# A change to a kernel

A Trainium2 kernel in raw Bass. Each change is traced through the code before it is run; then its result is given, and at the end why.

## The kernel

This version passes the check below. Parts that the changes do not touch are left out, as marked.

~~~python
from collections import namedtuple
from contextlib import ExitStack, contextmanager
import concourse.bass as bass
from concourse import mybir
ALU = mybir.AluOpType
ACT = mybir.ActivationFunctionType
F32 = mybir.dt.float32
F16 = mybir.dt.float16
I32 = mybir.dt.int32
I16 = mybir.dt.int16
AX = mybir.AxisListType
RADD = bass.bass_isa.ReduceOp.add
RMAX = bass.bass_isa.ReduceOp.max
P = 128
D = 512
DC = D // P
N = 2048
T = N // P
B = 4
GT = 512
G = N // GT
TG = GT // P
F = 2048
FC = F // P
H = 16
HD = D // H
# ... lines 27 to 29 left out
ROUND = 12582912.0
# ... lines 31 to 35 left out
class Steps:
    def __init__(self, engine, sem):
        self.engine, self.sem, self.base, self.n = engine, sem, 0, 0
    def done(self, instruction):
        self.n += 1
        instruction.then_inc(self.sem, 1)
        self.engine.wait_ge(self.sem, self.base + self.n)
    def later(self, instruction):
        self.n += 1
        instruction.then_inc(self.sem, 1)
    def catch_up(self):
        self.engine.wait_ge(self.sem, self.base + self.n)
    @contextmanager
    def loop(self, count, per):
        base, n = self.base, self.n
        with self.engine.Fori(0, count) as i:
            self.base, self.n = base + n + i * per, 0
            yield i
            assert self.n == per, self.n
        self.base, self.n = base, n + count * per
@contextmanager
def stage(k, *names):
    k.blocks += 1
    sems = [k.nc.alloc_semaphore(f"{n}_{k.blocks}") for n in names]
    with ExitStack() as ctx:
        k.stages += 1
        class Stage(namedtuple("Semaphores", names)):
            pass
        s = Stage(*sems)
        s.sb = lambda name, shape, dt: ctx.enter_context(k.nc.sbuf_tensor(f"s{k.stages}_{name}", shape, dt))
        s.block = ctx.enter_context(k.nc.Block())
        yield s
    k.nc.clear_and_free_semaphores(sems)
    k.nc.all_engine_barrier()
@contextmanager
def memory(k):
    with ExitStack() as ctx:
        k.stages += 1
        yield lambda name, shape, dt: ctx.enter_context(k.nc.sbuf_tensor(f"m{k.stages}_{name}", shape, dt))
def cols(i, n):
    return slice(i * n, (i + 1) * n)
# ... lines 77 to 115 left out
    R = 4
# ... lines 117 to 273 left out
def ternary_weights(k, w, out, scale, floor, add):
    rows, width = w.shape
    R, C = rows // P, width // P
    count = float(rows * width)
    SLAB = 2048
    S = R * width // SLAB
    with stage(k, *(f"slab{j}_loaded" for j in range(S)), "vsteps", "sum_ready", "total_ready", "slab_ready", "turned", "copied") as s:
        loaded = s[:S]
# ... lines 282 to 288 left out
        sums = s.sb("sums", [P, 1], F32)
        half = s.sb("half", [P, 2], F32)
        blocks = [(r, c) for r in range(R) for c in range(C)]
        BANK = 8
# ... lines 293 to 417 left out
        rows, width = w.shape
# ... lines 419 to 438 left out
def quantised_heads(k, src, w, bias, scale, sq=None, ints=None, parts=None):
# ... lines 440 to 448 left out
        inv = s.sb("inv", [P, H], F32)
# ... lines 450 to 526 left out
def quantised_values(k, cT, w, bias, values, sv):
    with stage(k, "bias_loaded", "vsteps", "projected", "biased", "numbers_ready", "turned", "copied") as s:
# ... lines 529 to 531 left out
        inv = s.sb("inv", [P, DC], F32)
# ... lines 533 to 558 left out
        def _(act):
            act.wait_ge(s.bias_loaded, 16)
            for n in range(DC * G):
                o, g = n // G, n % G
                act.wait_ge(s.projected, n + 1)
                act.activation(vT[:, o, cols(g, GT)], k.ps[:, n % 4, :], ACT.Identity,
                               bias=bias_c[:, o:o + 1]).then_inc(s.biased, 1)
# ... lines 566 to 583 left out
def attention_quantised(k, qT, sq, kT, values, o):
    LN255 = 5.541263545158426
    HALF = N // 2
    R = 3
    NT = H * T
    HEADS = H // R * R
    assert T % R == H % R == 1 and (NT - 4) % (2 * R) == 0
    with stage(k, "loaded0", "loaded1", "loaded2", "padded", "scored", "shift_ready", "exp_ready", "vsteps", "psteps",
               "values_ready", "turned", "half0_copied", "half1_copied", "mixed", "evacuated") as s:
        loaded = (s.loaded0, s.loaded1, s.loaded2)
        qs = s.sb("qs", [P, R, N], F16)
        ks = s.sb("ks", [P, R, N], F16)
        prob = s.sb("prob", [P, R, N], I16)
        probT = s.sb("probT", [P, R, T, P], F16)
        hv = s.sb("hv", [P, R, T, HD], F16)
        top2 = s.sb("top2", [P, 2], F32)
        ntop = s.sb("ntop", [P, 1], F32)
        shift = s.sb("shift", [P, R], F32)
        z = s.sb("z", [P, 2, NT], F32)
        sums = s.sb("sums", [P, NT], F32)
# ... lines 604 to 620 left out
        def _(pool):
# ... lines 622 to 626 left out
            def head_values(head):
                if head >= R:
                    pool.wait_ge(s.mixed, T * (head - R + 1))
                pool.tensor_copy(hv[:, head % R, :, :], values[:, :, cols(head, HD)]).then_inc(s.values_ready, 1)
# ... lines 631 to 641 left out
        def _(pe):
            def score(u, half, hb, t):
                for m in range(2):
                    j = pe.matmul(pair(u, half)[:, m, :], qs[:, hb, bass.ds(t * P, P)],
                                  ks[:, hb, cols(2 * half + m, 512)], start=True, stop=True)
                j.then_inc(s.scored, 1)
# ... lines 648 to 652 left out
            def mix(n, u, hb):
                pe.wait_ge(s.half0_copied, n + 2)
                pe.wait_ge(s.half1_copied, n + 1)
                for m in range(T):
                    j = pe.matmul(output, probT[:, u, m, :], hv[:, hb, m, :],
                                  start=(m == 0), stop=(m == T - 1))
                j.then_inc(s.mixed, 1)
# ... lines 660 to 701 left out
        def _(act):
            act.preload_act_table(ACT.Exp)
            def exp(n, u, half):
                act.activation(prob[:, u, cols(half, HALF)], pair(u, half).rearrange("p m n -> p (m n)"), ACT.Exp,
                               bias=shift[:, u:u + 1], scale=sq[:, bass.ds(n, 1)],
                               accum_out=z[:, half, bass.ds(n, 1)]).then_inc(s.exp_ready, 1)
            def copy(n, u):
                act.wait_ge(s.turned, 2 * n + 2)
                act.activation(probT[:, u, 8:16, :].rearrange("p m n -> p (m n)"), turned(1, I16),
                               ACT.Copy).then_inc(s.half1_copied, 1)
# ... lines 712 to 725 left out
        def _(dve):
# ... lines 727 to 739 left out
            def copy(n, u):
                dve.wait_ge(s.turned, 2 * n + 1)
                dve.tensor_copy(probT[:, u, 0:8, :].rearrange("p m n -> p (m n)"), turned(0, I16)
                                ).then_inc(s.half0_copied, 1)
# ... lines 744 to 802 left out
def quantised_rows(k, out, step, floor):
    R = 4
    with stage(k, "vsteps", "stats_ready", "var_ready", "rstd_ready", "numbers_ready", "turned", "copied") as s:
# ... lines 806 to 810 left out
        inv = s.sb("inv", [P, R], F32)
# ... lines 812 to 851 left out
def bit_ffn(k, xT, step, w, scale, gate):
    FW = 512
    NF = F // FW
    with stage(k, "lnw_loaded", "power_ready", "vsteps", "scales_ready", "ug_ready", "silu_ready", "hid_ready", "square_ready",
# ... lines 856 to 861 left out
        shifted = s.sb("shifted", [P, F], F32)
# ... lines 863 to 874 left out
        inv = s.sb("inv", [P, 1], F32)
# ... lines 876 to 958 left out
        def _(dve):
# ... lines 960 to 968 left out
            def step_of(t, u, more):
# ... lines 970 to 974 left out
                for f in range(NF):
# ... lines 976 to 989 left out
                    if f >= 2:
# ... lines 991 to 993 left out
                        last = dve.tensor_scalar(numbers[:, u, half], shifted[:, half], ROUND, None, ALU.subtract)
# ... lines 995 to 1007 left out
def transposed_projection(k, src, wT, bias, parts):
    with stage(k, "bias_loaded", "projected", "biased", "hi_ready", "lo_ready") as s:
# ... lines 1010 to 1027 left out
        def _(act):
            act.wait_ge(s.bias_loaded, 16)
            with act.Fori(0, G) as g:
                for o in range(DC):
                    act.wait_ge(s.lo_ready, DC * g)
                    act.wait_ge(s.projected, DC * g + o + 1)
                    act.activation(rows[:, o, :], k.ps[:, o, :], ACT.Identity,
                                   bias=bias_c[:, o:o + 1]).then_inc(s.biased, 1)
# ... lines 1036 to 1075 left out
    for r, (lq, lk) in enumerate(STACK):
        sp.dma_start(qs[cols(r, HD), b, :], qT[cols(a, HD), lq, c, :]).then_inc(loaded[b], 16)
        sp.dma_start(ks[cols(r, HD), b, :], kT[cols(a, HD), lk, c, :]).then_inc(loaded[b], 16)
def load_stacks(sp, s, loaded, qs, ks, qT, kT, per_head):
    for head in range(H):
        load_stack(sp, s, loaded, qs, ks, qT, kT, per_head, head)
def attention_clipped(k, qT, kT, values):
    SCALE = float(HD) ** -0.5
    S = D
    KT = S // P
    with stage(k, "even_loaded", "odd_loaded", "mask_loaded", "mask_ready", "scored", "clipped", "exp_ready", "mixed", "vsteps",
               "values_ready", "ones_ready",
               "sums_ready", "num_ready", "inverted", "divided", "hi_ready", "lo_ready", "even_stored", "odd_stored") as s:
        loaded = (s.even_loaded, s.odd_loaded)
        stored = (s.even_stored, s.odd_stored)
        qs = s.sb("qs", [P, 2, N], F16)
        ks = s.sb("ks", [P, 2, N], F16)
        hv = s.sb("hv", [P, 2, T, 2 * HD], F32)
# ... lines 1094 to 1097 left out
        prob = s.sb("prob", [P, 2, KT, S], F32)
        num = s.sb("num", [P, 2, S], F32)
        sums = s.sb("sums", [P, 2, S], F32)
        inv = s.sb("inv", [P, 2, S], F32)
# ... lines 1102 to 1121 left out
        def _(pe):
            pe.nop().then_inc(s.mixed, 2)
            def item(head, a, b, following):
                n = B * head + b
                for t in range(KT):
                    pe.wait_ge(s.clipped, KT * n + t + 1)
                    if following is not None:
                        score(*following, t)
                    if t == 0:
                        pe.wait_ge(s.num_ready, n + 1)
                    pe.wait_ge(s.exp_ready, KT * n + t + 1)
                    j = pe.matmul(k.ps[0:2 * HD, 4 + b % 2, :], hv[:, a, b * KT + t, :], prob[:, b % 2, t, :],
                                  start=(t == 0), stop=(t == KT - 1))
                j.then_inc(s.mixed, 1)
            def score(a, b, t):
                pe.matmul(k.ps[:, t, :], ks[:, a, b * S + t * P:b * S + (t + 1) * P],
                          qs[:, a, b * S:(b + 1) * S], start=True, stop=True).then_inc(s.scored, 1)
# ... lines 1139 to 1153 left out
        def _(act):
# ... lines 1155 to 1157 left out
            def exps(n, b):
                for t in range(KT):
                    act.wait_ge(s.clipped, KT * n + t + 1)
                    act.activation(prob[:, b % 2, t, :], prob[:, b % 2, t, :], ACT.Exp,
                                   bias=mbias[:, b * KT + t:b * KT + t + 1],
                                   scale=mscale[:, b * KT + t:b * KT + t + 1]).then_inc(s.exp_ready, 1)
            def numerator(head, parity, b):
                if b == 0:
                    act.wait_ge(s.divided, head + 1)
                act.wait_ge(s.sums_ready, B * head + b + 1)
                act.activation(num[cols(b, HD), parity, :], k.ps[0:HD, 4 + b % 2, :], ACT.Copy
                               ).then_inc(s.num_ready, 1)
# ... lines 1170 to 1173 left out
            def one_head(head, parity, parts_free=None, last=False):
                for b in range(B):
                    numerator(head, parity, b)
                    if not last or b < 2:
                        exps(B * head + b + 2, (b + 2) % B)
                    if b == 1 and parts_free is not None:
                        hi(head - 2, parity, parts_free)
# ... lines 1181 to 1194 left out
        def _(pool):
# ... lines 1196 to 1198 left out
            def head_values(head):
                if head >= 2:
                    pool.wait_ge(s.mixed, B * (head - 1) + 2)
                pool.tensor_copy(hv[:, head % 2, :, 0:HD], values[:, :, head, :]).then_inc(s.values_ready, 1)
            def divide(head):
                pool.wait_ge(s.num_ready, B * (head + 1) + 2)
                pool.wait_ge(s.inverted, B * (head + 1))
                if head:
                    pool.wait_ge(s.lo_ready, head)
                pool.tensor_tensor(out[:], num[:, head % 2, :], inv[:, head % 2, :], ALU.mult).then_inc(s.divided, 1)
# ... lines 1209 to 1223 left out
        def _(dve):
# ... lines 1225 to 1233 left out
            def gather(n, b, parity):
                v.catch_up()
                dve.wait_ge(s.mixed, n + 3)
                dve.tensor_copy(sums[cols(b, HD), parity, :], k.ps[HD:2 * HD, 4 + b % 2, :]).then_inc(s.sums_ready, 1)
            def invert(quarter, parity):
                v.later(dve.reciprocal(inv[:, parity, cols(quarter, P)], sums[:, parity, cols(quarter, P)]))
# ... lines 1240 to 1271 left out
def project_normalise_add(k, src, wT, gate):
    R = 4
    with stage(k, "loaded", "scaled", "beta_added", "projected", "biased", "vsteps", "var_ready", "rstd_ready",
# ... lines 1275 to 1288 left out
        def _(sp):
            sp.dma_start(rs[:], k.i.L2_xattn_residual_scale.partition_broadcast(P)).then_inc(s.loaded, 16)
            sp.dma_start(bo[:], k.i.L2_xattn_bo.partition_broadcast(P)).then_inc(s.loaded, 16)
            sp.dma_start(gamma[:], k.i.L2_xattn_ln_gamma.partition_broadcast(P)).then_inc(s.loaded, 16)
            sp.dma_start(beta[:], k.i.L2_xattn_ln_beta.partition_broadcast(P)).then_inc(s.loaded, 16)
# ... lines 1294 to 1304 left out
        def _(act):
            act.wait_ge(s.loaded, 64)
            act.activation(gamma[:], gamma[:], ACT.Copy, scale=k.gate[:, gate:gate + 1]).then_inc(s.scaled, 1)
            act.activation(beta[:], beta[:], ACT.Copy, scale=k.gate[:, gate:gate + 1]).then_inc(s.scaled, 1)
        @s.block.gpsimd
        def _(pool):
            pool.memset(power[:], -0.5).then_inc(s.scaled, 1)
            pool.wait_ge(s.scaled, 3)
            for t in range(T):
                pool.tensor_tensor(k.x[:, t, :], k.x[:, t, :], beta[:], ALU.add).then_inc(s.beta_added, 1)
# ... lines 1315 to 1321 left out
        def _(dve):
            v = Steps(dve, s.vsteps)
            dve.wait_ge(s.loaded, 64)
            v.done(dve.tensor_scalar(rs[:], rs[:], 0.0, 0.3, ALU.max, ALU.min))
            v.done(dve.tensor_tensor(rs2[:], rs[:], rs[:], ALU.mult))
            for i in range(T // R):
                for u in range(R):
                    dve.wait_ge(s.projected, R * i + u + 1)
                    dve.tensor_tensor(delta[:, u, :], k.ps[:, u, :], bo[:], ALU.add).then_inc(s.biased, 1)
# ... lines 1331 to 1335 left out
                dve.tensor_scalar(var[:], mv[:, :, 1], rs2[:, 0:1], LN_EPS, ALU.mult, ALU.add).then_inc(s.var_ready, 1)
# ... lines 1337 to 1355 left out
def quantised_weights(k, w, out, scale, kind):
    rows, width = w.shape
    R, C = rows // P, width // P
    SLAB = 2048
    S = R * width // SLAB
    BANK = 8
    with stage(k, *(f"slab{j}_loaded" for j in range(S)), "vsteps", "max_ready", "total_ready", "slab_ready", "turned", "copied") as s:
        loaded = s[:S]
# ... lines 1364 to 1369 left out
        inv = s.sb("inv", [P, R], F32)
        blocks = [(r, c) for r in range(R) for c in range(C)]
        @s.block.sync
        def _(sp):
            for j in range(S):
                per = SLAB // width if width < SLAB else 1
                sp.dma_start(nat[:, cols(j, SLAB)].rearrange("p (r c) -> p r c", r=per),
                             w.rearrange("(r p) c -> p r c", p=P)[:, cols(j, per), :]).then_inc(loaded[j], 16)
# ... lines 1378 to 1383 left out
        def _(dve):
            v = Steps(dve, s.vsteps)
            if kind == "fp8":
                for j in range(S):
                    dve.wait_ge(loaded[j], 16)
                    v.done(dve.tensor_reduce(part[:, j:j + 1], nat[:, cols(j, SLAB)], AX.X, ALU.max,
                                             apply_absolute_value=True))
                dve.tensor_reduce(top[:], part[:], AX.X, ALU.max).then_inc(s.max_ready, 1)
                tensor_scale(k, v, dve, s, top, total[:], scale, inv[:, 0:1])
            else:
                for j in range(S):
                    dve.wait_ge(loaded[j], 16)
# ... lines 1396 to 1399 left out
            for j in range(S):
                y = nat[:, cols(j, SLAB)]
                if kind == "fp8":
                    v.done(dve.tensor_scalar(y, y, inv[:, 0:1], None, ALU.mult))
                    fp8_round(v, dve, y, bits[:])
                    dve.tensor_tensor(numbers[:, cols(j, SLAB)], y, bits[:], ALU.subtract).then_inc(s.slab_ready, 1)
                    v.catch_up()
                    dve.wait_ge(s.slab_ready, j + 1)
                else:
# ... lines 1409 to 1411 left out
                    dve.tensor_scalar(numbers[:], nat[:], ROUND, None, ALU.subtract).then_inc(s.slab_ready, 1)
        @s.block.tensor
        def _(pe):
            for b in range(0, len(blocks), BANK):
                pe.wait_ge(s.slab_ready, -(-(b + BANK) * P // SLAB))
                if b >= 4 * BANK:
                    pe.wait_ge(s.copied, b // BANK - 3)
# ... lines 1419 to 1422 left out
        def _(act):
            for b in range(0, len(blocks), BANK):
                act.wait_ge(s.turned, b // BANK + 1)
                r, c = blocks[b]
                bank = k.ps16[:, b // BANK % 4, :]
                if C >= BANK:
                    act.activation(out[:, c:c + BANK, cols(r, P)], bank.rearrange("p (c n) -> p c n", n=P),
                                   ACT.Copy).then_inc(s.copied, 1)
                else:
                    act.activation(out[:, :, r * P:(r + BANK // C) * P].rearrange("p c (r n) -> p r c n", n=P),
                                   bank.rearrange("p (r c n) -> p r c n", c=C, n=P),
                                   ACT.Copy).then_inc(s.copied, 1)
def fp8_rows(k, out, scale):
    R = 4
    with stage(k, "vsteps", "stats_ready", "var_ready", "rstd_ready", "max_ready", "total_ready", "numbers_ready",
# ... lines 1438 to 1445 left out
        inv = s.sb("inv", [P, 1], F32)
# ... lines 1447 to 1453 left out
        def _(dve):
# ... lines 1455 to 1461 left out
            dve.tensor_reduce(top[:], amax[:], AX.X, ALU.max).then_inc(s.max_ready, 1)
# ... lines 1463 to 1475 left out
        def _(pe):
            with pe.Fori(0, T // R) as i:
                for u in range(R):
                    pe.wait_ge(s.numbers_ready, R * i + u + 1)
                    pe.wait_ge(s.copied, R * i)
                    for c in range(DC):
                        j = pe.transpose(k.ps16[:, u, cols(c, P)], numbers[:, u, cols(c, P)], k.ident[:])
                    j.then_inc(s.turned, 1)
        @s.block.scalar
        def _(act):
            with act.Fori(0, T // R) as i:
                for u in range(R):
                    act.wait_ge(s.turned, R * i + u + 1)
                    act.activation(out[:, :, bass.ds((R * i + u) * P, P)],
                                   k.ps16[:, u, 0:D].rearrange("p (c n) -> p c n", c=DC),
                                   ACT.Copy).then_inc(s.copied, 1)
def fp8_ffn(k, xT, wfc, wproj, sx, sfc, sproj, gate):
    with stage(k, "vsteps", "first_ready", "first_used", "max_ready", "total_ready", "scale_ready", "root_ready",
# ... lines 1494 to 1496 left out
        tops = s.sb("tops", [P, G * FC], F32)
# ... lines 1498 to 1510 left out
        def _(pe):
            def up(g, n, bank):
                for c in range(DC):
                    i = pe.matmul(k.ps[:, bank, :], wfc[:, c, cols(n, P)], xT[:, c, bass.ds(g * GT, GT)],
# ... lines 1515 to 1550 left out
        def _(pool):
# ... lines 1552 to 1559 left out
            with pool.Fori(0, G) as g:
                for n in range(FC):
                    pool.wait_ge(s.hid_ready, FC * g + max(n - A + 1, 0))
                    pool.wait_ge(s.magic_ready, FC * g + n + 1)
                    pool.tensor_tensor(summed[:, n % A, :], y[:, n % A, :], bits[:, n % A, :],
                                       ALU.add).then_inc(s.sum_ready, 1)
        @s.block.vector
        def _(dve):
            v = Steps(dve, s.vsteps)
            with dve.Fori(0, G) as g:
                for n in range(FC):
                    dve.wait_ge(s.first_ready, FC * g + n + 1)
                    dve.tensor_reduce(tops[:, bass.ds(g * FC + n, 1)], k.ps[:, n % 8, :], AX.X,
                                      ALU.max).then_inc(s.first_used, 1)
            dve.wait_ge(s.first_used, G * FC)
            v.done(dve.tensor_reduce(top[:], tops[:], AX.X, ALU.max))
            dve.tensor_scalar(top[:], top[:], 0.0, None, ALU.max).then_inc(s.max_ready, 1)
            v.done(dve.tensor_tensor(sxw[:], sx, sfc, ALU.mult))
            v.done(dve.tensor_tensor(factor[:], sproj, k.gate[:, gate:gate + 1], ALU.mult))
            dve.wait_ge(s.total_ready, 1)
            v.done(dve.tensor_tensor(total[:], total[:], sxw[:], ALU.mult))
            v.done(dve.tensor_tensor(total[:], total[:], total[:], ALU.mult))
            dve.tensor_scalar(sh[:], total[:], 1.0 / 448.0, 1e-6, ALU.mult, ALU.max).then_inc(s.scale_ready, 1)
            dve.wait_ge(s.scale_ready, 1)
            v.done(dve.tensor_tensor(factor[:], factor[:], sh[:], ALU.mult))
            with v.loop(G, FC) as g:
                def magic(n):
                    dve.wait_ge(s.square_ready, FC * g + n + 1)
                    v.done(dve.tensor_scalar(bits[:, n % A, :].bitcast(I32), y[:, n % A, :].bitcast(I32), 0x7F800000,
                                             None, ALU.bitwise_and))
                    dve.tensor_scalar(bits[:, n % A, :], bits[:, n % A, :], 2.0 ** -6, 1.5 * 2.0 ** 20, ALU.max,
                                      ALU.mult).then_inc(s.magic_ready, 1)
                def finish(n):
                    dve.wait_ge(s.hid_used, FC * g + max(n - Q + 1, 0))
                    dve.wait_ge(s.sum_ready, FC * g + n + 1)
                    dve.tensor_tensor(hid[:, n % Q, :], summed[:, n % A, :], bits[:, n % A, :],
                                      ALU.subtract).then_inc(s.hid_ready, 1)
                for n in range(FC):
                    magic(n)
                    if n:
                        finish(n - 1)
                finish(FC - 1)
                dve.wait_ge(s.hid_used, FC * (g + 1))
                for t in range(TG):
                    x = k.x[:, TG * g + t, :]
                    dve.scalar_tensor_tensor(x, k.ps[:, YB + t, :], factor[:, 0:1], x, ALU.mult,
                                             ALU.add).then_inc(s.y_used, 1)
# ... lines 1607 to 1734 stand in the diff
        bias_bc = s.sb("bias_bc", [P, D], F32)
        ws_col = s.sb("ws_col", [P, DC, P], F32)
        ws_bc = s.sb("ws_bc", [P, D], F32)
        y = s.sb("y", [P, 4, D], F32)
        @s.block.sync
        def _(sp):
            sp.dma_start(bias_bc[:], bias.partition_broadcast(P)).then_inc(s.bias_loaded, 16)
            out = k.x_out.rearrange("(t p) d -> p t d", p=P)
            for t in range(0, T, 4):
                sp.wait_ge(s.x_ready, t + 4)
                sp.dma_start(out[:, t:t + 4, :], k.x[:, t:t + 4, :]).then_inc(s.stored, 16)
            sp.wait_ge(s.stored, 16 * T // 4)
        @s.block.tensor
        def _(pe):
            pe.wait_ge(s.spread, DC)
            for c in range(DC):
                j = pe.matmul(k.ps[:, 7, cols(c, P)], ws_col[:, c, :], k.ident32[:], start=True, stop=True)
            j.then_inc(s.scale_ready, 1)
            with pe.Fori(0, T // 4) as i:
                for u in range(4):
                    pe.wait_ge(s.scaled, 4 * i)
                    for c in range(DC):
                        j = pe.matmul(k.ps[:, u, :], xT[:, c, bass.ds((4 * i + u) * P, P)], w[:, c, :],
                                      start=(c == 0), stop=(c == DC - 1))
                    j.then_inc(s.projected, 1)
        @s.block.scalar
        def _(act):
            act.wait_ge(s.bias_loaded, 16)
            act.activation(bias_bc[:], bias_bc[:], ACT.Copy, scale=k.gate[:, gate:gate + 1]).then_inc(s.bias_scaled, 1)
        @s.block.gpsimd
        def _(pool):
            pool.wait_ge(s.bias_scaled, 1)
            for t in range(T):
                pool.tensor_tensor(k.x[:, t, :], k.x[:, t, :], bias_bc[:], ALU.add).then_inc(s.bias_added, 1)
        @s.block.vector
        def _(dve):
            for c in range(DC):
                dve.tensor_copy(ws_col[:, c, :], wscale[:, c:c + 1].broadcast_to([P, P])).then_inc(s.spread, 1)
            dve.wait_ge(s.scale_ready, 1)
            dve.tensor_scalar(ws_bc[:], k.ps[:, 7, :], k.gate[:, gate:gate + 1], None, ALU.mult).then_inc(s.spread, 1)
            dve.wait_ge(s.spread, DC + 1)
            with dve.Fori(0, T // 4) as i:
                for u in range(4):
# ... lines 1778 to 1780 left out
                    dve.scalar_tensor_tensor(y[:, u, :], k.ps[:, u, :], step[:, bass.ds(t, 1)], ws_bc[:], ALU.mult,
                                             ALU.mult).then_inc(s.scaled, 1)
                for u in range(4):
# ... lines 1784 to 1787 left out
                    dve.tensor_tensor(x, x, y[:, u, :], ALU.add).then_inc(s.x_ready, 1)
def store(k):
    with stage(k, "stored") as s:
# ... lines 1791 to 1794 left out
def scaled_gate(k, out, gate, scale):
    with stage(k, "unused") as s:
        @s.block.vector
        def _(dve):
            dve.tensor_tensor(out, k.gate[:, gate:gate + 1], scale, ALU.mult)
def gated_layers(nc, inputs, out, stages=8):
# ... lines 1801 to 1804 left out
    with ExitStack() as ctx:
        def sb(name, shape, dt):
            return ctx.enter_context(nc.sbuf_tensor(name, shape, dt))
# ... lines 1808 to 1810 left out
        k.gate = sb("gate", [P, 8], F32)
        k.ident32 = sb("ident32", [P, P], F32)
        k.ident = sb("ident", [P, P], F16)
        k.scale = sb("scale", [P, 8], F32)
        k.ps = ctx.enter_context(nc.psum_tensor("ps", [P, 8, 512], F32))
# ... lines 1816 to 1821 left out
def layer0_xattn(k):
    with memory(k) as sb:
        cT = sb("cT", [P, 2, DC, N], F16)
        hT = sb("hT", [P, 2, DC, N], F16)
# ... lines 1826 to 1828 left out
def layer0_ffn(k):
    with memory(k) as sb:
        w = Weights(up=sb("w_up", [P, DC, F], F16), gate=sb("w_gate", [P, DC, F], F16),
# ... lines 1832 to 1834 left out
        ternary_weights(k, k.i.L0_ffn_W_gate, w.gate, k.scale[:, 1:2], 0.0, 1e-8)
        ternary_weights(k, k.i.L0_ffn_W_down, w.down, k.scale[:, 2:3], 0.0, 1e-8)
        scaled_gate(k, factor[:], 4, k.scale[:, 2:3])
        hT = sb("hT", [P, 2, DC, N], F16)
        transposed_parts(k, hT)
        ternary_ffn(k, hT, w, k.scale, factor[:])
def layer1_xattn(k):
    with memory(k) as sb:
        qT = sb("qT", [P, DC, N], F16)
        kT = sb("kT", [P, 2, DC, N], F16)
# ... lines 1845 to 1847 left out
        scale = float(HD) ** -0.5
        with memory(k) as sb2:
            wkv = sb2("wkv", [P, 2, DC, 2 * D], F16)
            cT = sb2("cT", [P, 2, DC, N], F16)
            transposed_parts(k, cT, k.ctx_in)
            split_weights(k, k.i.L1_xattn_Wkv, wkv)
            quantised_heads(k, cT, wkv[:, :, :, 0:D], k.i.L1_xattn_bkv[0:D], 1.0, parts=kT)
            quantised_values(k, cT, wkv, k.i.L1_xattn_bkv[D:2 * D], values, sv)
        with memory(k) as sb2:
            wq = sb2("wq", [P, 2, DC, D], F16)
            hT = sb2("hT", [P, 2, DC, N], F16)
            split_weights(k, k.i.L1_xattn_Wq, wq)
            transposed_parts(k, hT)
            quantised_heads(k, hT, wq, k.i.L1_xattn_bq, scale, sq=sq[:].rearrange("p (h t) -> p t h", t=T), ints=qT)
        o = sb("o", [P, H, T, HD], F32)
        attention_quantised(k, qT, sq, kT, values, o)
        with memory(k) as sb2:
            wp = sb2("wp", [P, 2, DC, D], F16)
            oT = sb2("oT", [P, 2, DC, N], F16)
# ... lines 1867 to 1880 left out
def layer2_xattn(k):
    with memory(k) as sb:
        qT = sb("qT", [P, 2, DC, N], F16)
        kT = sb("kT", [P, 2, DC, N], F16)
# ... lines 1885 to 1898 left out
        transposed_parts(k, wT, k.i.L2_xattn_Wo, T=D // P)
# ... lines 1900 to 1909 left out
def layer3_xattn(k):
    with memory(k) as sb:
        qT = sb("qT", [P, 2, DC, N], F16)
        kT = sb("kT", [P, 2, DC, N], F16)
        ctx = sb("ctx", [P, T, D], F32)
# ... lines 1915 to 1947 left out
~~~

## The check

Each version is built for the chip and then run in the instruction-level simulator with its race detector on. The run must end, and the outputs must be finite and agree with the reference within bounds. A version can fail by a data race, a semaphore race, a deadlock, NaN or inf, wrong values, a read of memory that it has not written, or a refusal by the build. The simulator fills memory that was never written with NaN and refuses most reads of bytes that still belong to an earlier tile.

## Change 1, to the kernel above

~~~diff
--- before.py
+++ after.py
@@ -1607,128 +1607,289 @@
 def attention_causal(k, qT, kT, ctx, gate):
     SCALE = float(HD) ** -0.5
     MASKED = -10000.0 / SCALE
+    ONE = 1024.0
     S = D
     KT = S // P
-    with stage(k, "even_loaded", "odd_loaded", "ctx_loaded", "mask_steps", "scored", "shift_ready", "exp_ready",
-               "turned", "copied", "mixed", "vsteps", "added") as s:
-        loaded = (s.even_loaded, s.odd_loaded)
-        qs = s.sb("qs", [P, 2, N], F16)
-        ks = s.sb("ks", [P, 2, N], F16)
-        above = s.sb("above", [P, P], F16)
-        prob = s.sb("prob", [P, KT, S], F32)
-        probT = s.sb("probT", [P, 2, KT, P], F32)
-        ntop = s.sb("ntop", [P, KT], F32)
-        shift = s.sb("shift", [P, KT], F32)
-        z = s.sb("z", [P, 2, KT], F32)
-        rz = s.sb("rz", [P, KT], F32)
-        out = s.sb("out", [P, KT, HD], F32)
+    R = 4
+    ROWS = 3 * HD
+    START = (0, 512, 896, 1152)
+    with stage(k, "loaded0", "loaded1", "loaded2", "loaded3", "shifted0", "shifted1", "shifted2", "shifted3",
+               "ctx_loaded", "consts_ready", "top_scored", "top_read", "hi_ready", "shift_ready", "shift_turned",
+               "shift_copied", "scored", "exp_ready", "mixed", "values_ready", "sums_ready", "num_ready", "inverted",
+               "divided", "out_turned", "added") as s:
+        loaded = s[0:4]
+        shifted = s[4:8]
+        qs = s.sb("qs", [P, R, N], F16)
+        ks = s.sb("ks", [P, R, N], F16)
+        hv = s.sb("hv", [P, 2, T, 2 * HD], F32)
+        later = s.sb("later", [P, P], F16)
+        laterT = s.sb("laterT", [P, P], F16)
+        prob = s.sb("prob", [P, 2, 1280], F32)
+        ntop = s.sb("ntop", [P, 2, KT], F32)
+        shift = s.sb("shift", [P, 2, 2, KT], F16)
+        shiftT = s.sb("shiftT", [2 * KT, B, P], F16)
+        num = s.sb("num", [P, 2, S], F32)
+        sums = s.sb("sums", [P, 2, S], F32)
+        inv = s.sb("inv", [P, 2, S], F32)
+        out = s.sb("out", [P, S], F32)
+        top_at = [k.ps[:, 0, 0:P], k.ps[:, 0, P:3 * P], k.ps[:, 1, 0:3 * P], k.ps[:, 2, 0:4 * P]]
+        at = [k.ps[:, 3, 0:4 * P], k.ps[:, 4, 0:3 * P], k.ps[:, 5, 0:2 * P], k.ps[:, 5, 2 * P:3 * P]]
+        mixed_at, turned_at = k.ps[:, 6, :], k.ps[:, 7, :]
         @s.block.sync
         def _(sp):
+            def load(head):
+                c, a, r = head // 4, head % 4, head % R
+                if head >= R:
+                    sp.wait_ge(s.scored, 3 * B * (head - R + 1))
+                for m, (lq, lk) in enumerate(((0, 0), (1, 0), (0, 1))):
+                    sp.dma_start(qs[cols(m, HD), r, :], qT[cols(a, HD), lq, c, :]).then_inc(loaded[r], 16)
+                    sp.dma_start(ks[cols(m, HD), r, :], kT[cols(a, HD), lk, c, :]).then_inc(loaded[r], 16)
+            load(0)
             sp.dma_start(ctx[:], k.ctx_in.rearrange("(t p) d -> p t d", p=P)).then_inc(s.ctx_loaded, 16)
-            load_stacks(sp, s, loaded, qs, ks, qT, kT, B * KT)
+            load(1)
+            load(2)
+            sp.wait_ge(s.consts_ready, 6)
+            for head in range(H):
+                for b in range(B):
+                    sp.wait_ge(s.shift_copied, B * head + b + 2)
+                    for l in range(2):
+                        sp.dma_start(qs[ROWS + l:ROWS + l + 1, head % R, b * S:(b + 1) * S],
+                                     shiftT[cols(l, KT), b, :]).then_inc(shifted[b], 16)
+                if head + 3 < H:
+                    load(head + 3)
         @s.block.gpsimd
         def _(pool):
-            pool.memset(above[:], 0.0).then_inc(s.mask_steps, 1)
-            pool.wait_ge(s.mask_steps, 1)
-            pool.affine_select(out=above[:], in_=above[:], compare_op=ALU.is_ge, fill=MASKED, base=0,
-                               pattern=[[-1, P]], channel_multiplier=1).then_inc(s.mask_steps, 1)
+            pool.memset(later[:], 0.0).then_inc(s.consts_ready, 1)
+            pool.memset(laterT[:], 0.0).then_inc(s.consts_ready, 1)
+            pool.memset(hv[:, :, :, HD:2 * HD], 1.0).then_inc(s.consts_ready, 1)
+            pool.wait_ge(s.consts_ready, 3)
+            pool.memset(qs[ROWS:P, :, :], 0.0).then_inc(s.consts_ready, 1)
+            pool.wait_ge(s.consts_ready, 4)
+            pool.memset(ks[ROWS:P, :, :], 0.0).then_inc(s.consts_ready, 1)
+            pool.wait_ge(s.consts_ready, 5)
+            pool.memset(ks[ROWS:ROWS + 2, :, :], ONE).then_inc(s.consts_ready, 1)
+            pool.wait_ge(s.consts_ready, 6)
+            pool.affine_select(out=later[:], in_=later[:], compare_op=ALU.is_ge, fill=MASKED, base=0,
+                               pattern=[[-1, P]], channel_multiplier=1).then_inc(s.consts_ready, 1)
+            pool.affine_select(out=laterT[:], in_=laterT[:], compare_op=ALU.is_ge, fill=MASKED, base=0,
+                               pattern=[[1, P]], channel_multiplier=-1).then_inc(s.consts_ready, 1)
+            pool.nop().then_inc(s.divided, 2)
+            def head_values(head):
+                if head >= 2:
+                    pool.wait_ge(s.mixed, B * (head - 1) + 2)
+                pool.tensor_copy(hv[:, head % 2, :, 0:HD], ctx[:, :, cols(head, HD)]).then_inc(s.values_ready, 1)
+            def divide(head):
+                pool.wait_ge(s.num_ready, B * (head + 1) + 1)
+                pool.wait_ge(s.inverted, B * (head + 1))
+                if head:
+                    pool.wait_ge(s.out_turned, head)
+                pool.tensor_tensor(out[:], num[:, head % 2, :], inv[:, head % 2, :], ALU.mult).then_inc(s.divided, 1)
+            pool.wait_ge(s.ctx_loaded, 16)
+            head_values(0)
+            head_values(1)
+            for head in range(1, H):
+                if head < H - 1:
+                    head_values(head + 1)
+                divide(head - 1)
+            divide(H - 1)
         @s.block.tensor
         def _(pe):
-            pe.nop().then_inc(s.turned, KT)
-            def score(a, b, q):
-                W = (q + 1) * P
-                pe.matmul(k.ps[:, q, 0:W], qs[:, a, b * S + q * P:b * S + (q + 1) * P], ks[:, a, b * S:b * S + W],
-                          start=True, stop=False)
-                pe.matmul(k.ps[:, q, q * P:W], k.ident[:], above[:], start=False, stop=True).then_inc(s.scored, 1)
-            def item(h, b, nxt, bank):
-                n = B * h + b
+            pe.nop().then_inc(s.mixed, 2)
+            def score_for_top(n, r, b):
                 for q in range(KT):
-                    pe.wait_ge(s.exp_ready, KT * n + q + 1)
-                    if nxt is not None:
-                        score(*nxt, q)
-                    pe.wait_ge(s.copied, KT * n + (1 if q == 3 else 0))
-                    for t in range(q + 1):
-                        j = pe.transpose(k.ps[:, 4 + q % 3, cols(t, P)], prob[:, q, cols(t, P)], k.ident32[:])
-                    j.then_inc(s.turned, 1)
+                    if q != 1:
+                        pe.wait_ge(s.top_read, 3 * n + max(q - 1, 0) + 1)
+                    W = (q + 1) * P
+                    pe.matmul(top_at[q], qs[0:ROWS, r, b * S + q * P:b * S + W], ks[0:ROWS, r, b * S:b * S + W],
+                              start=True, stop=False)
+                    j = pe.matmul(top_at[q][:, q * P:W], k.ident[:], later[:], start=False, stop=True)
                     if q:
-                        mix(h, b, q - 1, n)
-                mix(h, b, KT - 1, n)
-            def mix(h, b, q, n):
-                if q == 0:
-                    pe.wait_ge(s.added, n - 1 if b > 1 else B * h)
-                pe.wait_ge(s.copied, KT * n + q + 1)
-                for t in range(q + 1):
-                    j = pe.matmul(k.ps[:, 7, (b % 2 * KT + q) * HD:(b % 2 * KT + q + 1) * HD], probT[:, q % 2, t, :],
-                                  ctx[:, b * KT + t, bass.ds(h * HD, HD)], start=(t == 0), stop=(t == q))
+                        j.then_inc(s.top_scored, 1)
+            def turn_shift(n, b, bank_free):
+                pe.wait_ge(s.shift_ready, n + 1)
+                pe.wait_ge(s.added, bank_free)
+                pe.wait_ge(s.shift_copied, n + 1)
+                pe.transpose(turned_at.bitcast(F16)[0:2 * KT, 0:P], shift[:, b % 2, :, :].rearrange("p l q -> p (l q)"),
+                             k.ident[:]).then_inc(s.shift_turned, 1)
+            def score(n, r, b, head):
+                pe.wait_ge(shifted[b], 32 * (head + 2))
+                for t in range(KT):
+                    if t != 3:
+                        pe.wait_ge(s.exp_ready, 3 * n + t + 1)
+                    keys = slice(b * S + t * P, b * S + (t + 1) * P)
+                    pe.matmul(at[t], ks[:, r, keys], qs[:, r, b * S + t * P:(b + 1) * S], start=True, stop=False)
+                    j = pe.matmul(at[t][:, 0:P], k.ident[:], laterT[:], start=False, stop=True)
+                    if t != 2:
+                        j.then_inc(s.scored, 1)
+            def mix(n, a, b):
+                pe.wait_ge(s.num_ready, n + 1)
+                for t in range(KT):
+                    if t != 3:
+                        pe.wait_ge(s.exp_ready, 3 * n + t + 4)
+                    j = pe.matmul(mixed_at[0:2 * HD, t * P:S], hv[:, a, b * KT + t, :],
+                                  prob[:, b % 2, START[t]:START[t] + S - t * P], start=(t == 0), stop=(t == KT - 1))
                 j.then_inc(s.mixed, 1)
-            def heads(hp, last):
-                for a in range(2):
-                    for b in range(B):
-                        if b < B - 1:
-                            nxt = (a, b + 1)
-                        elif last and a == 1:
-                            nxt = None
-                        else:
-                            pe.wait_ge(loaded[1 - a], 128 * (hp + a) + 128)
-                            nxt = (1 - a, 0)
-                        item(2 * hp + a, b, nxt, 0)
-            pe.wait_ge(s.mask_steps, 2)
-            pe.wait_ge(s.ctx_loaded, 16)
-            pe.wait_ge(s.even_loaded, 128)
-            for q in range(KT):
-                score(0, 0, q)
-            with pe.Fori(0, H // 2 - 1) as hp:
-                heads(hp, False)
-            heads(H // 2 - 1, True)
+            def turn_output(head):
+                pe.wait_ge(s.divided, head + 3)
+                for q in range(KT):
+                    j = pe.transpose(turned_at[:, cols(q, P)], out[:, cols(q, P)], k.ident32[:])
+                j.then_inc(s.out_turned, 1)
+            def one_head(head, r, loads, finish, last=False):
+                pe.wait_ge(s.values_ready, head + 1)
+                for b in range(B):
+                    n = B * head + b
+                    if finish and b == 2:
+                        pe.wait_ge(s.shift_copied, n + 5 if not last else B * H + 1)
+                        turn_output(head - 2)
+                    if not last:
+                        if b == 0:
+                            pe.wait_ge(loaded[(r + 1) % R], loads)
+                        score_for_top(n + B, (r + 1) % R, b)
+                    if b < B - 1:
+                        score(n + 1, r, b + 1, head)
+                    elif not last:
+                        score(n + 1, (r + 1) % R, 0, head + 1)
+                    mix(n, r % 2, b)
+                    if not last:
+                        turn_shift(n + B, b, (head - 1 + (b >= 2) if finish else 1))
+            pe.wait_ge(s.consts_ready, 8)
+            pe.wait_ge(loaded[0], 96)
+            for b in range(B):
+                score_for_top(b, 0, b)
+                turn_shift(b, b, 1)
+            score(0, 0, 0, 0)
+            one_head(0, 0, 96, False)
+            one_head(1, 1, 96, False)
+            with pe.Fori(0, H // R - 1) as c:
+                for a in range(R):
+                    one_head(R * c + 2 + a, (2 + a) % R, 96 * (c + 1 + (a + 3) // R), True)
+            one_head(H - 2, 2, 96 * (H // R), True)
+            one_head(H - 1, 3, None, True, last=True)
+            pe.wait_ge(s.added, H - 1)
+            turn_output(H - 2)
+            pe.wait_ge(s.added, H)
+            turn_output(H - 1)
         @s.block.scalar
         def _(act):
             act.preload_act_table(ACT.Exp)
-            with act.Fori(0, H) as h:
+            for b in range(B):
+                act.nop().then_inc(shifted[b], 32)
+            act.nop().then_inc(s.num_ready, 1)
+            act.nop().then_inc(s.shift_copied, 1)
+            act.nop().then_inc(s.exp_ready, 3)
+            def copy_shift(n, b, head):
+                act.wait_ge(shifted[b], 32 * (head + 1))
+                act.wait_ge(s.shift_turned, n + 1)
+                act.activation(shiftT[:, b, :], turned_at.bitcast(F16)[0:2 * KT, 0:P], ACT.Copy
+                               ).then_inc(s.shift_copied, 1)
+            def exps(n, b):
+                act.wait_ge(s.mixed, n + 1)
+                for j in range(3):
+                    width = (4 - j) * P if j < 2 else 3 * P
+                    act.wait_ge(s.scored, 3 * n + j + 1)
+                    act.activation(prob[:, b % 2, START[j]:START[j] + width], k.ps[:, 3 + j, 0:width], ACT.Exp,
+                                   scale=SCALE).then_inc(s.exp_ready, 1)
+            def numerator(n, b, parity, head):
+                if b == 0:
+                    act.wait_ge(s.divided, head + 1)
+                act.wait_ge(s.sums_ready, n + 1)
+                act.activation(num[cols(b, HD), parity, :], mixed_at[0:HD, :], ACT.Copy).then_inc(s.num_ready, 1)
+            def one_head(head, parity, first=False, last=False):
                 for b in range(B):
-                    for q in range(KT):
-                        n = KT * (B * h + b) + q
-                        W = (q + 1) * P
-                        act.wait_ge(s.turned, n + 1)
-                        act.wait_ge(s.shift_ready, n + 1)
-                        act.activation(prob[:, q, 0:W], k.ps[:, q, 0:W], ACT.Exp, bias=shift[:, q:q + 1], scale=SCALE,
-                                       accum_out=z[:, b % 2, q:q + 1]).then_inc(s.exp_ready, 1)
+                    n = B * head + b
+                    if b:
+                        numerator(n - 1, b - 1, parity, head)
+                    elif not first:
+                        numerator(n - 1, B - 1, 1 - parity, head - 1)
+                    if not last or b < B - 1:
+                        exps(n + 1, (b + 1) % B)
+                    if not last:
+                        copy_shift(n + B, b, head + 1)
+            for b in range(B):
+                copy_shift(b, b, 0)
+            exps(0, 0)
+            one_head(0, 0, first=True)
+            one_head(1, 1)
+            with act.Fori(0, H // 2 - 2) as i:
+                for a in range(2):
+                    one_head(2 * i + 2 + a, a)
+            one_head(H - 2, 0)
+            one_head(H - 1, 1, last=True)
+            numerator(B * H - 1, B - 1, 1, H - 1)
         @s.block.vector
         def _(dve):
-            v = Steps(dve, s.vsteps)
-            def maximum(n, q):
-                dve.wait_ge(s.scored, KT * n + q + 1)
-                v.done(dve.tensor_reduce(ntop[:, q:q + 1], k.ps[:, q, 0:(q + 1) * P], AX.X, ALU.max, negate=True))
-                dve.tensor_scalar(shift[:, q:q + 1], ntop[:, q:q + 1], SCALE, None, ALU.mult).then_inc(s.shift_ready, 1)
-            def copy(n, q):
-                dve.wait_ge(s.turned, KT * n + q + 1 + KT)
-                dve.wait_ge(s.mixed, KT * n + max(q - 1, 0))
-                dve.tensor_copy(probT[:, q % 2, 0:q + 1, :],
-                                k.ps[:, 4 + q % 3, 0:(q + 1) * P].rearrange("p (t n) -> p t n", n=P)
-                                ).then_inc(s.copied, 1)
-            def finish(h, b, n):
+            v = Steps(dve, s.inverted)
+            def tops(n, b):
+                u = b % 2
+                for q in range(KT):
+                    if q != 0:
+                        dve.wait_ge(s.top_scored, 3 * n + q)
+                    else:
+                        dve.wait_ge(s.top_scored, 3 * n + 1)
+                    j = dve.tensor_reduce(ntop[:, u, q:q + 1], top_at[q], AX.X, ALU.max, negate=True)
+                    if q:
+                        j.then_inc(s.top_read, 1)
+                dve.wait_ge(s.top_read, 3 * n + 6)
+                dve.tensor_scalar(shift[:, u, 0, :], ntop[:, u, :], 1.0 / ONE, None, ALU.mult).then_inc(s.hi_ready, 1)
+                dve.wait_ge(s.hi_ready, n + 1)
+                dve.scalar_tensor_tensor(shift[:, u, 1, :], ntop[:, u, :], 1.0 / ONE, shift[:, u, 0, :], ALU.mult,
+                                         ALU.subtract).then_inc(s.shift_ready, 1)
+            def gather(n, b, parity):
+                dve.wait_ge(s.mixed, n + 3)
+                dve.tensor_copy(sums[cols(b, HD), parity, :], mixed_at[HD:2 * HD, :]).then_inc(s.sums_ready, 1)
+            def invert(quarter, parity):
+                v.later(dve.reciprocal(inv[:, parity, cols(quarter, P)], sums[:, parity, cols(quarter, P)]))
+            def gather_and_invert(n, b, parity, head):
                 v.catch_up()
-                dve.wait_ge(s.exp_ready, KT * n + KT)
-                v.done(dve.reciprocal(rz[:], z[:, b % 2, :]))
-                v.done(dve.tensor_scalar(rz[:], rz[:], k.gate[:, gate:gate + 1], None, ALU.mult))
-                dve.wait_ge(s.mixed, KT * n + KT)
-                v.done(dve.tensor_tensor(out[:], k.ps[:, 7, b % 2 * KT * HD:(b % 2 + 1) * KT * HD].rearrange(
-                    "p (q d) -> p q d", d=HD), rz[:].unsqueeze(2).broadcast_to([P, KT, HD]), ALU.mult))
-                x = k.x[:, b * KT:(b + 1) * KT, bass.ds(h * HD, HD)]
-                dve.tensor_tensor(x, x, out[:], ALU.add).then_inc(s.added, 1)
-                dve.wait_ge(s.added, n + 1)
-            def head(h, last):
+                gather(n, b, parity)
+                dve.wait_ge(s.sums_ready, n + 1)
+                dve.wait_ge(s.divided, head)
+                invert(b, 1 - parity)
+            def add(head):
+                dve.wait_ge(s.out_turned, head + 1)
+                for q in range(KT):
+                    x = k.x[:, q:T:KT, bass.ds(head * HD, HD)]
+                    j = dve.scalar_tensor_tensor(x, turned_at[:, cols(q, P)].rearrange("p (b d) -> p b d", b=B),
+                                                 k.gate[:, gate:gate + 1], x, ALU.mult, ALU.add)
+                j.then_inc(s.added, 1)
+            def one_head(head, parity, last=False):
                 for b in range(B):
-                    n = B * h + b
-                    for q in range(KT):
-                        if not (last and b == B - 1):
-                            maximum(n + 1, q)
-                        copy(n, q)
-                    finish(h, b, n)
-            for q in range(KT):
-                maximum(0, q)
-            with v.loop(H - 1, B * (KT + 3)) as h:
-                head(h, False)
-            head(H - 1, True)
+                    n = B * head + b
+                    if b:
+                        gather_and_invert(n - 1, b - 1, parity, head)
+                    else:
+                        gather_and_invert(n - 1, B - 1, 1 - parity, head - 1)
+                    if b == 2:
+                        add(head - 2)
+                    if not last:
+                        tops(n + B, b)
+            dve.nop().then_inc(s.top_read, 3)
+            dve.nop().then_inc(s.added, 1)
+            for b in range(B):
+                tops(b, b)
+            for b in range(B):
+                if b:
+                    gather(b - 1, b - 1, 0)
+                tops(B + b, b)
+            for b in range(B):
+                n = B + b
+                if b:
+                    gather_and_invert(n - 1, b - 1, 1, 1)
+                else:
+                    gather(n - 1, B - 1, 0)
+                tops(n + B, b)
+            with v.loop(H // 2 - 2, 2 * B) as i:
+                for a in range(2):
+                    one_head(2 * i + 2 + a, a)
+            one_head(H - 2, 0)
+            one_head(H - 1, 1, last=True)
+            gather_and_invert(B * H - 1, B - 1, 1, H - 1)
+            add(H - 2)
+            dve.wait_ge(s.sums_ready, B * H)
+            dve.wait_ge(s.divided, H)
+            for b in range(B):
+                invert(b, 1)
+            add(H - 1)
 def int8_linear(k, xT, step, w, wscale, bias, gate):
     with stage(k, "bias_loaded", "bias_scaled", "bias_added", "spread", "scale_ready", "projected", "scaled",
                "x_ready", "stored") as s:
~~~

### Trace

1. The diff, in order.
   - The header and stage line add ONE=1024, R=4, ROWS=96, START and a new set of semaphores (loaded0-3, shifted0-3 and others).
   - The buffers become qs/ks [P,4,N], hv, later/laterT, prob [P,2,1280], ntop, shift, shiftT [8,4,128], num/sums/inv and out. top_at takes banks 0-2, at banks 3-5, mixed_at bank 6, turned_at bank 7.
   - sync gets three-row stack loads and two shift DMAs per (head, b) into qs rows 96 and 97.
   - gpsimd gets constants, head_values and divide.
   - tensor gets score_for_top, turn_shift, score, mix and turn_output.
   - scalar gets copy_shift, exps and numerator.
   - vector gets tops, gather, invert and add.

2. Space. Bytes per partition: 16384+16384+8192+512+10240+32+32+1024+12288+2048 = 67136. The printed qT, kT and ctx, with an assumed 32 KiB for k.x, give 131072. The sum is 198208 against about 212992. Some layer 3 lines are left out, so the total is not complete.

3. Arithmetic. `later` keeps p-j>=0 with query on the partition. `laterT` keeps j-p>=0 with key on the partition. Both are causal. MASKED is about -56569, which fits fp16. Rows 96/97 contribute 1024*(hi+lo) of -top/1024, and rows 98-127 are zeroed in both qs and ks. `shift` is [P,l,q], so its transpose has row 4l+q. The DMA of `shiftT[cols(l, KT), b, :]` lays q-major 512 values on `b*S..`, matching query q*P+p. Any rounding of the shift enters numerator and sum alike and cancels in the division.

4. Legality. The DMA has a [1,512] destination and a [4,128] source, both 512 elements, with partitions in dim 0 of each. Whether the builder insists on equal shapes is not shown. Engine starts are 0, 32, 64 and 96. The F16 transpose writes an F16 view, as it must. hv is [P,64], so the output is `mixed_at[0:64]`. GpSimd touches no PSUM.

5. Top scores. top_read starts at 3. PE q=0 waits 3n+1, which is q=1 of n-1 read; q=2 waits 3n+2 and q=3 waits 3n+3. Bank 0 holds q=0 and q=1. Could DVE read q=0 while PE writes q=1? DVE waits `3 * n + 1`, incremented only after q=1, so no. The wait 3n+6 covers all three counted reads before `shift` is formed. Does `shift[:, u]` get overwritten under transpose n-2? top_scored 3n+3 comes after turn_shift(n-1) on PE, whose matmuls finish in order.

6. Scores. exp_ready starts at 3. score(n,t) waits 3n+t+1, which is exps(n-1), j=t. at[2] and at[3] share bank 5; the third scored increment comes after t=3, and exps j=2 reads both with width 384 into 896..1280. START[3]=1152 matches. at[3]'s start clears bits of at[2], but at[2] gets no later addition, so its data stays. Its columns P:2P saw no stop flag; the Trainium skill says last_mm has no observable effect.

7. Mix. exps(n) waits mixed n+1, which is 2+(n-1), so mix(n-2) has released prob. mix waits 3n+t+4 = 3+3n+t+1. num_ready n+1 means numerator(n-1) is done, and that waited for sums_ready n, so gather(n-1) is done too. Bank 6 is free. t=0 starts all 512 columns and later t adds on t*P:S.

8. Shift DMAs. shifted[b] starts at 32 by an ACT nop. Head h brings it to 32(h+2), which score waits for. copy_shift for head h waits 32(h+1), so the preceding DMAs have read shiftT. SP waits shift_copied 4h+b+2 = 1+(n+1). Each next pair follows a copy that waited for the full count, so no increments mix. One warning of the Trainium skill's DMA page applies: a DMA semaphore should be dedicated and be 0 at first DMA use. Here it stands at 32 before the first DMA. The counts are consistent, since the nops precede the ACT copy that releases SP; whether a checker objects is not shown.

9. Loads. Each head adds 96. In the loop a=0, c=0 waits loaded[3]>=96 for head 3; a=1 waits loaded[0]>=192 for head 4; a=3, c=2 gives 96*4 on loaded[2] for head 14. The call for head 14 waits 384 on loaded[3] for head 15. load(4) waits scored 12, head 0 finished. load(head) is always issued before that head's shift DMA, so rows 96/97 are covered by the same release.
   Constants: SP waits consts_ready 6 and PE waits 8. Overlapping memsets of ks are separated by the wait for 5.

10. Bank 7. For head h at b=2, turn_output waits shift_copied n+5, which is the copy of n+3, the last transpose issued. Later turn_shift calls for b>=2 wait added h = 1+(h-1), so add(h-2) has read. For b<2, h-1 suffices. At the last head the wait is 65 = 1+64. Afterwards added 15 means add(13), and 16 means add(14). No ACT and DVE read overlaps there.

11. Inverts. Head 1 gives 3 increments; heads 2-13 give 48, matching `v.loop(H // 2 - 2, 2 * B)` at 8 per trip; head 14 gives 4 and head 15 gives 4, making 59. The tail adds 1 and then 4, making 64. divide(0) waits 4, met at head 2, b=0. divide(14) waits 60 and divide(15) waits 64. Can gather for head h, b=0 overwrite sums still being inverted? Quarter 3 of head h-2 is inverted one slot earlier, and `v.catch_up()` stands before the gather. inv reuse waits divided h, which is divide(h-3), same parity. num reuse waits divided h+1, divide(h-2).

12. Deadlock trial at head 2.
   - DVE b=0: gather of mix 7, invert, tops(12).
   - Pool: head_values(2) waits mixed 6, then divide(0) with inverted 4 and num_ready 5, the latter from numerator(3) in ACT head 1.
   - PE b=2: shift_copied 15 needs copy 11, whose tops ran at DVE b=1 and whose DMA wait shifted[1]>=128 is head 2's shift, already copied during head 1. turn_output(0) then releases add(0), and DVE proceeds to tops(14).
   - SP: load(5) waits scored 24, head 1 done, needed later by PE head 4 and, as SP issues in order, passed before head 3's shift DMAs.

   The tail repeats this: add(14), divided 16 (divide 13), inverts, divide(15), turn_output(15), add(15). No cycle appears.

13. Output. out holds (b,d) on partitions; its transpose gives queries by (b,d), and `k.x[:, q:T:KT, ...]` picks t=4b+q. The gate is applied once. PE waits values_ready h+1, and hv reuse waits mixed 4(h-1)+2, which is head h-2 done.

14. No ordering or value fault was found. The riskiest access is the shift DMA into qs rows 96/97 beside the matmuls, closed by `pe.wait_ge(shifted[b], 32 * (head + 2))` and by the `scored` wait in `load`. Residual risks are the unequal DMA shapes, the preset DMA semaphore and unseen memory in layer 3. The forecast is a pass.

Verdict before the run: it passes the check (chance of passing: 77 in 100).

### Result

The version passed the check.

## Why change 1 passed

A near version failed with a data race:

~~~text
PsumBankConflict: PSUM bank conflict (core 0): PE WRITE(ps) and the earlier Activation READ(ps) both use PSUM bank 7, partitions 0-31, and nothing orders them: the earlier instruction is Activation instruction #2013 and engine PE is only synchronized with Activation instructions through #2012.
Prior Instruction I-18260 : ACT Activation wait:S[shift_turned_44]>=1 out=[dt.float16@s55_shiftT_set:[[512, 8], [1, 128]]] in=[dt.float16@ps_set+7168:[[8192, 8], [1, 128]], 0, 1, 0] func=ActivationFunctionType.Copy  update:S[shift_copied_44]++1
[cut]
~~~

From that version to this one:

~~~diff
--- before.py
+++ after.py
@@ -1652,5 +1652,5 @@
             for head in range(H):
                 for b in range(B):
-                    sp.wait_ge(s.shift_copied, B * head + b + 1)
+                    sp.wait_ge(s.shift_copied, B * head + b + 2)
                     for l in range(2):
                         sp.dma_start(qs[ROWS + l:ROWS + l + 1, head % R, b * S:(b + 1) * S],
@@ -1709,4 +1709,5 @@
                 pe.wait_ge(s.shift_ready, n + 1)
                 pe.wait_ge(s.added, bank_free)
+                pe.wait_ge(s.shift_copied, n + 1)
                 pe.transpose(turned_at.bitcast(F16)[0:2 * KT, 0:P], shift[:, b % 2, :, :].rearrange("p l q -> p (l q)"),
                              k.ident[:]).then_inc(s.shift_turned, 1)
@@ -1739,5 +1740,5 @@
                     n = B * head + b
                     if finish and b == 2:
-                        pe.wait_ge(s.shift_copied, n + 4 if not last else B * H)
+                        pe.wait_ge(s.shift_copied, n + 5 if not last else B * H + 1)
                         turn_output(head - 2)
                     if not last:
@@ -1775,4 +1776,5 @@
                 act.nop().then_inc(shifted[b], 32)
             act.nop().then_inc(s.num_ready, 1)
+            act.nop().then_inc(s.shift_copied, 1)
             act.nop().then_inc(s.exp_ready, 3)
             def copy_shift(n, b, head):
~~~

Bank 7 is the narrowest place. `turn_shift` writes eight partitions of `turned_at`, ACT's `copy_shift` reads them, and the next `turn_shift` writes the same bytes.

In the near version, `turn_shift` waited only for `shift_ready` and `added`. In the prologue neither says anything about ACT. In the prologue, PE could issue the transpose for n=1 once DVE had formed that shift, while ACT was still copying n=0. The message names a PE write against an Activation read with `wait:S[shift_turned_44]>=1`, which is the copy of n=0, on PSUM bank 7. The message is cut before the PE instruction, so the n=1 transpose is likely.

The passing version adds `pe.wait_ge(s.shift_copied, n + 1)`. `act.nop().then_inc(s.shift_copied, 1)` makes the count start at 1, so n+1 means copies 0 to n-1 are done. The SP wait and the wait before `turn_output` each rise by one for that extra count.

`turn_output` is ordered after all issued copies by `n + 5`. DVE's reads are ordered before later transposes by `added`.

The deciding rule, from the message and the Trainium skill's PSUM page, is that two engines touching one bank and quadrant must be ordered. Program order on PE does not order it against ACT.

On a chip. No chip run of this version is shown, and a pass in the simulator leaves that open.

The trace in hindsight. The forecast was right, but no step closed the access that decided the case. Step 10 treated bank 7 only for `turn_output` and `added`. It never set one `turn_shift` against the previous `copy_shift`, and the added `shift_copied` wait is not quoted.

Step 12 is false where it says "shift_copied 15 needs copy 11". The count starts at 1, so 15 needs copies 0 to 13, the last being copy 13. The rest of that line, tops at DVE b=1 and `shifted[1]>=128`, fits copy 13.

The result settles for the simulator the doubts of steps 4 and 8, the unequal DMA shapes and the preset DMA semaphore. It also settles step 2's incomplete space total, which rested on left-out lines and an assumed size for `k.x`.

To carry over. When one PSUM bank is reused by successive writes that another engine copies out, check that each write waits for the previous copy, starting with the first two trips of the prologue, and recount every wait on a semaphore that is given a preset.
